# A change to a kernel

A Trainium2 kernel in raw Bass. Each change is traced through the code before it is run; then its result is given, and at the end why.

## The inputs

From the reference program:

~~~python
kernel_name = 'mk_prb_d1_jaxref_r4_4b6281'
~~~

The reference program's inputs, by name, type and shape:

~~~text
L0_attn_hidden_states: float32 [1, 2048, 512]
L0_attn_in_proj_w: float32 [2048, 512]
L0_attn_conv_w: float32 [1024, 4]
L0_attn_conv_b: float32 [1024]
L0_attn_x_proj_w: float32 [64, 1024]
L0_attn_dt_proj_w: float32 [1024, 32]
L0_attn_dt_proj_b: float32 [1024]
L0_attn_A: float32 [1024, 16]
L0_attn_D: float32 [1024]
L0_attn_out_proj_w: float32 [512, 1024]
L0_ffn_gate_w: float32 [64, 512]
L0_ffn_w_gate: float32 [64, 512, 352]
L0_ffn_w_up: float32 [64, 512, 352]
L0_ffn_w_down: float32 [64, 352, 512]
L0_ffn_sw_gate: float32 [512, 704]
L0_ffn_sw_up: float32 [512, 704]
L0_ffn_sw_down: float32 [704, 512]
~~~

## The kernel

This version passes the check below. Parts that the changes do not touch are left out, as marked.

~~~python
from contextlib import ExitStack
import concourse.bass as bass
from concourse import mybir
F32 = mybir.dt.float32
I32 = mybir.dt.int32
U32 = mybir.dt.uint32
F32R = mybir.dt.float32r
ALU = mybir.AluOpType
ACT = mybir.ActivationFunctionType
AX = mybir.AxisListType.X
P = 128
T, H = 2048, 512
KH = H // P
CH = 512
NCH = T // CH
TJ = CH // P
DI, NS, RANK, TAPS = 1024, 16, 32, 4
ND = DI // P
STEPS = NCH * ND
E, TOPK, CAP, I = 64, 6, 64, 352
NP = E // 2
ISH = 704
NI = (ISH + P - 1) // P
ITAIL = ISH - (NI - 1) * P
IK = [(0, 128), (128, 128), (256, 96)]
XS = H + E
ROWS = T + CAP
GS = 2
NG = NS // GS
EPS = 1e-5
HD = P // 2
JD = 4
BTC = JD * NS
# ... lines 34 to 36 left out
NBUF = 4
assert NP == STEPS
def stage1(nc, io, keep):
    with ExitStack() as ctx:
        def sb(name, shape, dt=F32):
            return ctx.enter_context(nc.sbuf_tensor(name, shape, dt))
        def ps(name, shape):
            return ctx.enter_context(nc.psum_tensor(name, shape, F32))
        def sem(name):
            return ctx.enter_context(nc.semaphore(name))
        ssm, ident, gidx, sidx = keep["ssm"], keep["ident"], keep["gidx"], keep["sidx"]
# ... lines 48 to 54 stand in the diff
        cw = sb("conv_w", [P, ND, TAPS])
        cb = sb("conv_b", [P, ND])
        stats = sb("ln_stats", [P, TJ, 6])
        mv = sb("ln_mean_var", [P, TJ, 2])
        vare = sb("ln_var_eps", [P, TJ])
# ... lines 60 to 66 stand in the diff
        sm = sb("exp_sum", [P, TJ])
        rs = sb("exp_rsum", [P, TJ])
        m8 = sb("top8", [P, TJ, 8])
        ix = sb("top8_index", [P, TJ, 8], U32)
        ixf = sb("top8_index_f", [P, TJ, 8])
        eioi = sb("expert_iota_i", [P, TJ, E], I32)
        eio = sb("expert_iota", [P, TJ, E])
        tioi = sb("token_rank_i", [P, NCH * TJ], I32)
# ... lines 75 to 81 stand in the diff
        lst = sb("slot_rank", [E, CAP])
        lt1 = sb("slot_tmp1", [E, CAP])
        lt2 = sb("slot_tmp2", [E, CAP])
        lidx = sb("slot_token", [E, CAP])
        lid2 = sb("slot_token_pairs", [NP, 2 * CAP])
        xr = sb("conv_in", [P, ND, CH + TAPS - 1])
        xt = sb("conv_out", [P, ND, CH])
# ... lines 89 to 95 stand in the diff
        pV = pS[0:E, :]
        pL_gather = pIn[0][:, 0:NP]
        pL_scatter = pIn[1][0:CAP, 0:E]
        s_x, s_w = sem("x_loaded"), sem("weights_loaded")
        s_const, s_ident = sem("constants_set"), sem("identity_set")
        s_var, s_rstd, s_xn = sem("var_ready"), sem("rstd_ready"), sem("xn_ready")
        s_xT, s_xnT = sem("xT_in_psum"), sem("xnT_ready")
        s_lps, s_lT, s_lg = sem("logitsT_in_psum"), sem("logitsT_ready"), sem("logits_in_psum")
        s_sh, s_ex, s_sc = sem("shift_ready"), sem("exp_ready"), sem("scores_ready")
        s_val, s_vps, s_V, s_list = sem("rank_ready"), sem("rankT_in_psum"), sem("rankT_ready"), sem("chunk_searched")
        s_in, s_acc, s_conv, s_xt = sem("in_proj_in_psum"), sem("conv_first_tap"), sem("conv_done"), sem("conv_out_ready")
        s_sps, s_ssm = sem("ssm_in_psum"), sem("ssm_ready")
        s_xns, s_xts, s_bcs = sem("xn_stored"), sem("xt_stored"), sem("bc_stored")
        s_whi, s_wlo, s_xhi, s_xlo = (sem(f"{n}_in_ready") for n in ("w_hi", "w_lo", "x_hi", "x_lo"))
        s_win = [sem(f"w_in_loaded{n}") for n in range(3)]
# ... lines 111 to 117 stand in the diff
        for d in range(2, ND):
# ... lines 119 to 125 stand in the diff
        @block.sync
        def _(sp):
            def load_x(c):
                if c > 0:
                    sp.wait_ge(s_x, 16 * c)
                sp.dma_start(x[:, TJ * c:TJ * c + TJ, :], io["x"][c * CH:(c + 1) * CH, :].rearrange("(j p) h -> p j h", p=P)).then_inc(s_x, 16)
            load_x(0)
            sp.dma_start(wgate[:, :, :], io["w_router"]).then_inc(s_w, 16)
            sp.dma_start(wxp[:, :, :], io["w_x_proj"]).then_inc(s_w, 16)
            sp.dma_start(cw[:, :, :], io["conv_w"]).then_inc(s_w, 16)
            sp.dma_start(cb[:, :], io["conv_b"]).then_inc(s_w, 16)
            for n in range(3):
                sp.dma_start(win[:, w_cut[n]:w_cut[n + 1], :], io["w_in"][:, w_cut[n]:w_cut[n + 1], :]).then_inc(s_win[n], 16)
            for c in range(1, NCH):
# ... lines 140 to 195 stand in the diff
            pool.memset(ident[:, :], 0.0).then_inc(s_ident, 1)
            pool.memset(mhalf[:, :], -0.5).then_inc(s_const, 1)
            pool.wait_ge(s_ident, 1)
            pool.affine_select(out=ident[:, :], in_=ident[:, :], compare_op=ALU.not_equal, fill=1.0, base=0,
                               pattern=[[-1, P]], channel_multiplier=1).then_inc(s_ident, 1)
# ... lines 201 to 213 stand in the diff
            def w_lo(c, n):
                half, d = order[n]
# ... lines 216 to 236 stand in the diff
            dve.memset(V[:, :], 0.0).then_inc(s_dve, 1)
            dve.wait_ge(s_const, 4)
# ... lines 239 to 300 stand in the diff
                chain(dve.reciprocal(rs[:, :], sm[:, :]))
# ... lines 302 to 315 stand in the diff
                                            ixf[:, :, k:k + 1].to_broadcast([P, TJ, E]), ALU.is_equal))
                settled()
                chain(dve.tensor_reduce(chosen[:, :, :].rearrange("p j e -> p (j e)"),
# ... lines 319 to 347 stand in the diff
            dve.tensor_copy(gidx[:, 0:NP], pL_gather).then_inc(s_idx, 1)
            dve.tensor_copy(gidx[:, NP:], pL_gather[:, 0:1]).then_inc(s_idx, 1)
            dve.tensor_copy(sidx[:, 1:], pL_scatter).then_inc(s_idx, 1)
            dve.tensor_copy(sidx[:, 0:1], pL_scatter[:, 0:1]).then_inc(s_idx, 1)
            dve.wait_ge(s_idx, 4)
# ... lines 353 to 489 stand in the diff
def stage2(nc, io, keep):
    with ExitStack() as ctx:
        def sb(name, shape, dt=F32):
            return ctx.enter_context(nc.sbuf_tensor(name, shape, dt))
        def ps(name, shape):
            return ctx.enter_context(nc.psum_tensor(name, shape, F32))
        def sem(name):
            return ctx.enter_context(nc.semaphore(name))
        ident, sel, gidx, sidx = keep["ident"], keep["sel"], keep["gidx"], keep["sidx"]
        diag, Cb, A, Dp, dtb = keep["diag"], keep["C"], keep["A"], keep["D"], keep["dt_b"]
        tile_in, BT, load_C, load_xT = keep["tile_in"], keep["BT"], keep["load_C"], keep["load_xT"]
        wdt, ts, xa = tile_in.wdt, tile_in.ts, tile_in.xa
        s_par, s_xa, s_wdt, s_diag, s_C = keep["s_par"], tile_in.s_xa, tile_in.s_wdt, keep["s_diag"], keep["s_C"]
        wg, wu, s_wg, s_wu = tile_in.wg, tile_in.wu, tile_in.s_wg, tile_in.s_wu
        gb, yo, si = (keep[n] for n in ("gated", "expert_y", "scatter_rows"))
        s_gst, s_sa, s_sb = keep["s_gst"], keep["s_sa"], keep["s_sb"]
        wd = sb("w_down_pair", [P, 2, len(IK), H])
        xs, sz = sb("xt_for_skip", [P, CH]), sb("silu_gate_tile", [P, CH])
# ... lines 508 to 510 left out
        dtxT = sb("dt_x_T", [P, 2, JD * P])
# ... lines 512 to 514 left out
        carry = sb("state_carry", [P, ND + STEPS, NS])
        xg = sb("tokens_of_pair", [P, 2, XS])
        xgT = sb("tokens_T", [P, KH, P])
# ... lines 518 to 537 left out
        s_xTps, s_xT, s_gps, s_ups, s_sg, s_hh, s_hTps, s_hT, s_yps, s_yo = (
# ... lines 539 to 541 left out
        s_past = sem("wait_passed2")
# ... lines 543 to 546 left out
        def _(sp):
            sp.sem_inc(s_gst, 32)
            sp.sem_inc(s_xs, 32)
            def load_wd(i):
                for m, (at, k) in enumerate(IK):
                    sp.dma_start(wd[0:k, :, m, :], io["w_down"][i][:, at:at + k, :].rearrange("a p h -> p a h")).then_inc(s_wd, 16)
# ... lines 553 to 555 left out
            for i in range(STEPS):
# ... lines 557 to 560 left out
                else:
                    sp.sem_inc(s_wdt[i % 2], 32)
# ... lines 563 to 575 left out
                else:
                    sp.sem_inc(s_xa, 16)
                sp.wait_ge(s_g, i + 1)
                sp.dma_start(xs[:, :], io["xt_d"][i]).then_inc(s_xs, 16)
                sp.dma_start(sz[:, :], io["sz_d"][i]).then_inc(s_xs, 16)
# ... lines 581 to 584 left out
                else:
                    sp.dma_start(wu[:, :, :, :].rearrange("p a k i -> p (a k i)"), io["sw_up"]).then_inc(keep["s_w3"], 16)
                sp.wait_ge(s_yps, i + 2)
                load_wd(i + 1)
            sp.wait_ge(s_g, STEPS + 1)
            sp.dma_start(io["g_d"][STEPS], gb[:, 1, :]).then_inc(s_gst, 16)
            sp.wait_ge(s_dtr, 32 * (STEPS + 1))
        @block.gpsimd
        def _(pool):
# ... lines 594 to 596 left out
            pool.iota(si[:, :, :], [[0, 2], [0, 2]], base=T, channel_multiplier=1).then_inc(s_si, 1)
            pool.wait_ge(s_yz, 1)
            for half in range(2):
                own = slice(half * CAP // 2, (half + 1) * CAP // 2)
                pool.dma_start(io["moe_a"][T:ROWS, :][own, :], yo[own, 0, :]).then_inc(s_sa, 16)
                pool.dma_start(io["moe_b"][T:ROWS, :][own, :], yo[own, 0, :]).then_inc(s_sb, 16)
            def gather(n, u):
                pool.tensor_copy(gi[:, u:u + 1], gidx[:, n:n + 1] if isinstance(n, int) else gidx[:, bass.ds(n, 1)]).then_inc(s_gi, 1)
                pool.wait_ge(s_gi, n + 1)
                pool.sem_inc(s_past, 1)
                pool.indirect_dma_start(xg[:, u, :], None, io["xn_d"],
                                        bass.IndirectOffsetOnAxis(ap=gi[:, u:u + 1].bitcast(U32), axis=0)).then_inc(s_xg[u], 16)
            def scatter(n, u, last=False):
# ... lines 610 to 612 left out
                if not last:
                    for a in range(2):
                        at = n + NP * a
# ... lines 616 to 644 left out
        def _(dve):
# ... lines 646 to 662 left out
            def gate(n, u):
# ... lines 664 to 907 left out
def stage3(nc, io, keep):
    with ExitStack() as ctx:
        def sb(name, shape, dt=F32):
            return ctx.enter_context(nc.sbuf_tensor(name, shape, dt))
        def ps(name, shape):
            return ctx.enter_context(nc.psum_tensor(name, shape, F32))
        def sem(name):
            return ctx.enter_context(nc.semaphore(name))
        xT = keep["C"]
        swg, swu = (w[:, :, :, :].rearrange("p a k i -> p (a k i)").rearrange("p (k i) -> p k i", i=ISH)
                    for w in (keep["tile_in"].wg, keep["tile_in"].wu))
# ... lines 919 to 922 left out
        wp = [sb(f"sw_parts_{n}", [P, 2, 2, KH, P], F32R) for n in ("hi", "lo")]
# ... lines 924 to 932 left out
        s_w, s_gc, s_xc = sem("weights3_loaded"), sem("gated_loaded"), sem("residuals_loaded")
        s_gu, s_sg, s_hs, s_o = sem("shared_gu_in_psum"), sem("shared_silu_ready"), sem("shared_h_ready"), sem("out_in_psum")
        s_xhi, s_xlo = sem("x_hi_ready"), sem("x_lo_ready")
        s_whi, s_wlo = sem("shared_w_hi_ready"), sem("shared_w_lo_ready")
        kp = [sb(f"out_parts_{n}", [P, 2, 2, CH], F32R) for n in ("hi", "lo")]
        s_khi, s_klo, s_kused = sem("out_hi_ready"), sem("out_lo_ready"), sem("out_parts_used")
        s_past = sem("wait_passed3")
# ... lines 940 to 945 left out
        rows = [min(P, ISH - m * P) for m in range(NI)]
        NK = ND + NI
        tiles = [(gc[:, d, :], wo[:, d, :], P) for d in range(ND)] + [(hs[0:n, m, :], swd[m][0:n, :], n) for m, n in enumerate(rows)]
# ... lines 949 to 976 left out
        def _(pool):
            pool.sem_inc(s_base, 1)
            def residuals(c):
# ... lines 980 to 982 left out
                own = slice(TJ * c, TJ * c + TJ) if isinstance(c, int) else bass.ds(TJ * c, TJ)
# ... lines 984 to 990 left out
        def _(dve):
# ... lines 992 to 995 left out
            def w_lo(tile, m):
                for a, w in enumerate((swg, swu)):
                    dve.wait_ge(s_whi, 2 * tile + (a + 1))
                    dve.tensor_tensor(wp[1][:, m % 2, a, :, 0:rows[m]], w[:, :, m * P:m * P + rows[m]],
                                      wp[0][:, m % 2, a, :, 0:rows[m]], ALU.subtract).then_inc(s_wlo, 1)
# ... lines 1001 to 1025 left out
        def _(act):
            def x_hi(c):
                own = slice(0, KH) if isinstance(c, int) else bass.ds(KH * c, KH)
# ... lines 1029 to 1034 left out
            def w_hi(m):
                for a, w in enumerate((swg, swu)):
                    act.activation(wp[0][:, m % 2, a, :, 0:rows[m]], w[:, :, m * P:m * P + rows[m]], ACT.Copy).then_inc(s_whi, 1)
            w_hi(0)
            w_hi(1)
            def silus(c):
                for m, n in enumerate(rows):
                    act.wait_ge(s_gu, NI * c + (m + 1))
                    act.wait_ge(s_hs, NI * c + (m + 1))
                    act.activation(sg[0:n, m % 2, :], pG[m % 2][0:n, :], ACT.Silu).then_inc(s_sg, 1)
# ... lines 1045 to 1047 left out
            def k_hi(c, k):
# ... lines 1049 to 1053 left out
                for a, src in enumerate(tiles[k][:2]):
                    act.activation(kp[0][0:tiles[k][2], k % 2, a, :], src, ACT.Copy).then_inc(s_khi, 1)
            act.wait_ge(s_w, 16 * (NI + 1))
            act.wait_ge(keep["s_sa"], 16 * (STEPS + 4))
            act.wait_ge(keep["s_sb"], 16 * (STEPS + 4))
# ... lines 1059 to 1068 left out
        def _(pe):
            pe.sem_inc(s_kused, 2)
            with pe.Fori(0, NCH) as c:
                pe.wait_ge(s_xlo, c + 1)
                pe.sem_inc(s_past, 1)
                for m, n in enumerate(rows):
                    pe.wait_ge(s_wlo, 2 * NI * c + (2 * m + 2))
                    pe.wait_ge(s_hs, NI * c + (m + 1))
                    pe.sem_inc(s_past, 1)
                    for pX, a in ((pG, 0), (pU, 1)):
                        parts = [(w, x, k) for w, x in ((1, xhi), (0, xlo), (0, xhi)) for k in range(KH)]
# ... lines 1080 to 1084 left out
                for k in range(NK):
                    pe.wait_ge(s_klo, 2 * NK * c + (2 * k + 2))
                    pe.sem_inc(s_past, 1)
# ... lines 1088 to 1095 left out
class TileInputs:
    def __init__(self, nc, io, ctx):
        sb = lambda name, shape: ctx.enter_context(nc.sbuf_tensor(name, shape, F32))
        self.io = io
# ... lines 1100 to 1103 left out
        self.wu = sb("w_up_pair", [P, 2, KH, I])
        self.s_wg = ctx.enter_context(nc.semaphore("w_gate_loaded"))
        self.s_wu = ctx.enter_context(nc.semaphore("w_up_loaded"))
        self.s_xa = ctx.enter_context(nc.semaphore("xt_for_dtx_loaded"))
        self.s_wdt = [ctx.enter_context(nc.semaphore(f"dt_operands_loaded{u}")) for u in range(2)]
    def load_xa(self, sp, i):
        sp.dma_start(self.xa[:, :], self.io["xt_d"][i]).then_inc(self.s_xa, 16)
    def load_gate(self, sp, i):
        sp.dma_start(self.wg[:, :, :, :], self.io["w_gate"].rearrange("n a (p k) i -> n p a k i", k=KH)[i]).then_inc(self.s_wg, 16)
    def load_up(self, sp, i):
        sp.dma_start(self.wu[:, :, :, :], self.io["w_up"].rearrange("n a (p k) i -> n p a k i", k=KH)[i]).then_inc(self.s_wu, 16)
    def load_dt(self, sp, i):
        u = i % 2
        sp.dma_start(self.wdt[:, u, :], self.io["w_dt"][i % ND]).then_inc(self.s_wdt[u], 16)
        sp.dma_start(self.ts[:, u, :], self.io["ts_d"][i // ND]).then_inc(self.s_wdt[u], 16)
def layer_kernel(nc, io):
    with ExitStack() as ctx:
        sb = lambda name, shape, dt=F32: ctx.enter_context(nc.sbuf_tensor(name, shape, dt))
        sem = lambda name: ctx.enter_context(nc.semaphore(name))
        keep = {
            "ident": sb("identity", [P, P]),
            "sel": sb("sum_over_parity", [P, HD]),
            "BT": sb("B_by_token", [P, (NCH + 1) * BTC]),
            "gidx": sb("gather_lists", [P, NP + 1], I32),
            "sidx": sb("scatter_lists", [CAP, E + 1], I32),
            "diag": sb("B_diagonals", [P, 2 * ND, CH]),
            "C": sb("C_bcast", [P, 2 * ND, CH]),
            "A": sb("A_par", [P, ND, NS]),
            "D": sb("D_par", [P, 2 * ND]),
            "dt_b": sb("dt_bias", [P, ND + 1]),
            "tile_in": TileInputs(nc, io, ctx),
            "s_sel": sem("sum_weights_set"),
            "s_par": sem("params_loaded"),
# ... lines 1137 to 1144 left out
        def load_C(sp, c, a):
            at, own = ND * (c % 2) + a, slice(c * CH, c * CH + CH)
            for p in range(2):
                row = NS + ND * p + a
                sp.dma_start(keep["C"][p * HD:p * HD + HD, at, :], io["bc_d"][row:row + 1, own].to_broadcast([HD, CH])).then_inc(keep["s_C"], 16)
        def load_xT(sp, c):
# ... lines 1151 to 1157 stand in the diff
            "expert_y": sb("expert_y", [P, 2, H]),
            "scatter_rows": sb("scatter_rows", [CAP, 2, 2], I32),
        })
        stage2(nc, io, keep)
        stage3(nc, io, keep)
def kernel(**inputs):
# ... lines 1164 to 1169 left out
    wdt = np.ascontiguousarray(v["dt_proj_w"].T.reshape(RANK, ND, P).transpose(1, 0, 2))
    col = lambda a: np.ascontiguousarray(a.reshape(ND, P).T)
# ... lines 1172 to 1174 left out
    by_parity = [xpw[:RANK]] + [xpw[RANK + at + p:RANK + at + NS:2] for at in (0, NS) for p in range(2)]
    arrays = {
        "x": v["hidden_states"].reshape(T, H),
        "w_in": tiled(wi.T).reshape(P, KH, 2 * ND, P).transpose(0, 2, 1, 3).reshape(P, 2 * ND, KH * P),
        "conv_w": tiled(v["conv_w"]),
        "conv_b": col(v["conv_b"]),
        "w_x_proj": tiled(np.concatenate(by_parity).T),
        "w_dt": wdt,
        "dt_b": np.concatenate([dtb, dtb[:, :1]], axis=1),
        "A": v["A"].reshape(ND, 2, P // 2, NS // 4, 2, 2).transpose(5, 2, 0, 3, 1, 4).reshape(P, ND, NS),
        "D": np.concatenate([col(v["D"])] * 2, axis=1),
        "w_out": tiled(v["out_proj_w"].T),
        "w_router": tiled(v["gate_w"].T),
# ... lines 1188 to 1193 left out
    io = {k: nc.dram_tensor(f"in_{k}", a.shape, F32, kind="ExternalInput").ap() for k, a in arrays.items()}
# ... lines 1195 to 1197 left out
        io[name] = nc.dram_tensor(name, shape, F32, kind="Internal").ap()
# ... lines 1199 to 1202 left out
~~~

## The check

Each version is built for the chip and then run in the instruction-level simulator with its race detector on. The run must end, and the outputs must be finite and agree with the reference within bounds. A version can fail by a data race, a semaphore race, a deadlock, NaN or inf, wrong values, a read of memory that it has not written, or a refusal by the build. The simulator fills memory that was never written with NaN and refuses most reads of bytes that still belong to an earlier tile. The race detector takes semaphore waits and drains, with what follows from them, as order. Queue order serves between TensorE's matmuls and transposes, except in the row-tile case below; on another engine it does not order a compute instruction's write after an earlier compute instruction's read, whatever the distance. It also counts as data races, when nothing orders them, two engines on one PSUM bank and 32-partition quadrant, reads included; two matmuls from different row tiles of one tiling mode into one bank and quadrant; and two Pool instructions in which different Q7 cores both read or both write the same 16 partitions, the cores being counted from each operand's start partition. A wait on an engine's compute instruction covers its earlier compute instructions. Most reads of SBUF or PSUM bytes last written under another tensor's name are refused, padding included.

## Change 1, to the kernel above

~~~diff
--- before.py
+++ after.py
@@ -48,7 +48,7 @@
         x, win, tile_in = keep["diag"], keep["C"], keep["tile_in"]
         sel, BT, diag = keep["sel"], keep["BT"], keep["diag"]
         wp = [sb(f"w_in_parts_{n}", [P, 2, KH * P], F32R) for n in ("hi", "lo")]
-        xp = [sb(f"xT_parts_{n}", [P, KH, CH], F32R) for n in ("hi", "lo")]
+        xp = [sb(f"xT_parts_{n}", [P, 2, KH, CH], F32R) for n in ("hi", "lo")]
         xnT = sb("xn_T", [P, KH, CH])
         wgate = sb("w_router", [P, KH, E])
         wxp = sb("w_x_proj", [P, ND, E])
@@ -60,7 +60,7 @@
         mhalf = sb("minus_half", [P, TJ])
         rstd = sb("ln_rstd", [P, TJ])
         xs = sb("xn_scores", [P, TJ, XS])
-        lT = sb("logits_T", [E, CH])
+        lT = sb("logits_T", [2 * E, CH // 2])
         mx = sb("logit_max", [P, TJ])
         sh = sb("logit_shift", [P, TJ, E])
         ex = sb("logit_exp", [P, TJ, E])
@@ -75,7 +75,7 @@
         tio = sb("token_rank", [P, NCH * TJ])
         sioi = sb("slot_iota_i", [E, CAP], I32)
         sio = sb("slot_iota", [E, CAP])
-        eq = sb("chosen_k", [P, TOPK, TJ * E])
+        eq = tile_in.wu[:, :, :, :].rearrange("p a k i -> p (a k i)")[:, 0:TOPK * TJ * E].rearrange("p (k n) -> p k n", k=TOPK)
         chosen = sb("chosen", [P, TJ, E])
         val = sb("rank_if_chosen", [P, TJ, E])
         V = sb("rank_candidates", [E, CAP + CH])
@@ -89,7 +89,7 @@
         zero = sb("zeros", [P, XS])
         sz = sb("silu_gate", [P, 2, CH])
         pT = ps("p_xT", [P, KH, CH])
-        pL = ps("p_logits_ssm", [E, CH])
+        pL = ps("p_logits_ssm", [2 * E, CH])
         pIn = [ps(f"p_in{b}", [P, CH]) for b in range(2)]
         pS = ps("p_small", [P, CH])
         lg = pS[:, 0:TJ * E].rearrange("p (j e) -> p j e", j=TJ)
@@ -111,7 +111,6 @@
         s_zps, s_sz, s_szs = sem("gate_in_psum"), sem("silu_gate_ready"), [sem(f"silu_gate_stored{b}") for b in range(2)]
         s_z, s_zd = sem("zeros_set"), sem("zeros_stored")
         s_dve, s_halo = sem("vector_chain"), sem("halo_moved")
-        s_past = sem("wait_passed")
         s_lid, s_lps2, s_idx = sem("lists_ready"), sem("lists_in_psum"), sem("lists_stored")
         s_xTs, s_btps, s_bt = sem("xnT_stored"), sem("BT_in_psum"), sem("BT_ready")
         order = [("x", 0), ("x", 1)]
@@ -119,7 +118,7 @@
             order += [("x", d)] + ([("gate", d - 2)] if d - 2 < ND // 2 else [])
         order += [("gate", d) for d in range(ND // 2, ND)]
         w_cut = (0, ND // 2, ND + ND // 2, 2 * ND)
-        LATE = 2
+        LATE, RSTD_AT, RANKS_AT, RANKS_TURN, X_TURN, PER_CHUNK = 2, 10, 6, 9, 12, (T // P) // (NCH - 1)
         bank = {tile: n % 2 for n, tile in enumerate(order)}
         xn_v = io["xn_d"][0:T, :].rearrange("(c j p) h -> c p j h", p=P, j=TJ)
         block = ctx.enter_context(nc.Block())
@@ -140,56 +139,54 @@
                 load_x(c)
             sp.wait_ge(s_z, 1)
             sp.dma_start(io["xn_d"][T:ROWS, :], zero[0:CAP, :]).then_inc(s_zd, 16)
-            def clear_sums(rows):
+            def clear_sums(n):
+                rows = slice(n * P, (n + 1) * P)
                 sp.dma_start(io["moe_a"][rows, :], zero[:, 0:H]).then_inc(s_zd, 16)
                 sp.dma_start(io["moe_b"][rows, :], zero[:, 0:H]).then_inc(s_zd, 16)
-            per = (T // P) // (NCH - 1)
-            for n in range(per * (NCH - 1), T // P):
-                clear_sums(slice(n * P, (n + 1) * P))
-            for b in range(2):
-                sp.sem_inc(s_szs[b], 16)
-            def chunk(c, last=False):
-                def store_gates(tiles):
-                    for d in tiles:
-                        sp.wait_ge(s_sz, ND * c + (ND + d + 1))
-                        sp.dma_start(io["sz_d"][ND * c + d], sz[:, d % 2, :]).then_inc(s_szs[d % 2], 16)
-                def own(at, n):
-                    return slice(c * CH + at, c * CH + at + n) if last else bass.ds(c * CH + at, n)
+            def store_gates(c, tiles):
+                for d in tiles:
+                    sp.wait_ge(s_sz, ND * c + d + 1)
+                    sp.dma_start(io["sz_d"][ND * c + d], sz[:, d % 2, :]).then_inc(s_szs[d % 2], 16)
+            for c in range(NCH):
                 sp.wait_ge(s_xnT, c + 1)
                 sp.dma_start(io["xnT_d"][c], xnT[:, :, :]).then_inc(s_xTs, 16)
                 sp.wait_ge(s_sc, c + 1)
                 sp.dma_start(xn_v[c], xs[:, :, :]).then_inc(s_xns, 16)
-                store_gates(range(ND // 2))
+                store_gates(c, range(ND // 2))
                 sp.wait_ge(s_xt, ND * c + ND)
                 sp.dma_start(io["xt_d"][0:STEPS].rearrange("(c d) p t -> c p d t", d=ND)[c], xt[:, :, :]).then_inc(s_xts, 16)
-                store_gates(range(ND // 2, ND - LATE))
-                if last:
+                store_gates(c, range(ND // 2, ND - LATE))
+                if c == NCH - 1:
                     for a in range(ND):
                         keep["load_C"](sp, 0, a)
                     tile_in.load_gate(sp, 0)
                     tile_in.load_up(sp, 0)
                 sp.wait_ge(s_ssm, c + 1)
-                sp.dma_start(io["ts_d"][c], ssm[0:RANK, :]).then_inc(s_bcs, 16)
-                sp.dma_start(io["bc_d"][:, own(0, CH)], ssm[RANK:E, :]).then_inc(s_bcs, 16)
-                store_gates(range(ND - LATE, ND))
-            with sp.Fori(0, NCH - 1) as c:
-                chunk(c)
-                for n in range(per):
-                    clear_sums(bass.ds(c * (per * P) + n * P, P))
-            sp.dma_start(keep["A"][:, :, :], io["A"]).then_inc(keep["s_par"], 16)
-            sp.dma_start(keep["D"][:, :], io["D"]).then_inc(keep["s_par"], 16)
-            sp.dma_start(keep["dt_b"][:, :], io["dt_b"]).then_inc(keep["s_par"], 16)
-            tile_in.load_dt(sp, 0)
-            tile_in.load_xa(sp, 0)
-            tile_in.load_dt(sp, 1)
-            chunk(NCH - 1, last=True)
+                for h in range(2):
+                    own = slice(c * CH + h * CH // 2, c * CH + (h + 1) * CH // 2)
+                    sp.dma_start(io["ts_d"][c][:, h * CH // 2:(h + 1) * CH // 2], ssm[E * h:E * h + RANK, :]).then_inc(s_bcs, 16)
+                    sp.dma_start(io["bc_d"][:, own], ssm[E * h + RANK:E * h + E, :]).then_inc(s_bcs, 16)
+                store_gates(c, range(ND - LATE, ND))
+                if c < NCH - 1:
+                    for n in range(c * PER_CHUNK, (c + 1) * PER_CHUNK):
+                        clear_sums(n)
+                if c == 0:
+                    for n in range((NCH - 1) * PER_CHUNK, T // P):
+                        clear_sums(n)
+                if c == NCH - 2:
+                    sp.dma_start(keep["A"][:, :, :], io["A"]).then_inc(keep["s_par"], 16)
+                    sp.dma_start(keep["D"][:, :], io["D"]).then_inc(keep["s_par"], 16)
+                    sp.dma_start(keep["dt_b"][:, :], io["dt_b"]).then_inc(keep["s_par"], 16)
+                    tile_in.load_dt(sp, 0)
+                    tile_in.load_xa(sp, 0)
+                    tile_in.load_dt(sp, 1)
             for b in range(2):
-                sp.wait_ge(s_szs[b], 16 * (STEPS // 2 + 1))
+                sp.wait_ge(s_szs[b], 16 * STEPS // 2)
             sp.wait_ge(s_zd, 16 * (1 + 2 * T // P))
-            sp.wait_ge(s_xns, 16 * (NCH + 1))
-            sp.wait_ge(s_xts, 16 * (NCH + 1))
-            sp.wait_ge(s_xTs, 16 * (NCH + 1))
-            sp.wait_ge(s_bcs, 32 * NCH)
+            sp.wait_ge(s_xns, 16 * NCH)
+            sp.wait_ge(s_xts, 16 * NCH)
+            sp.wait_ge(s_xTs, 16 * NCH)
+            sp.wait_ge(s_bcs, 64 * NCH)
         @block.gpsimd
         def _(pool):
             pool.memset(zero[:, :], 0.0).then_inc(s_z, 1)
@@ -201,13 +198,9 @@
             pool.iota(eioi[:, :, :], [[0, TJ], [1, E]], base=0, channel_multiplier=0).then_inc(s_const, 1)
             pool.iota(tioi[:, :], [[-P, NCH * TJ]], base=T, channel_multiplier=-1).then_inc(s_const, 1)
             pool.iota(sioi[:, :], [[1, CAP]], base=0, channel_multiplier=0).then_inc(s_const, 1)
-            pool.sem_inc(s_xns, 16)
-            pool.sem_inc(s_xts, 16)
-            pool.sem_inc(s_xTs, 16)
             pool.memset(BT[:, NCH * BTC:], 0.0).then_inc(keep["s_sel"], 1)
             pool.wait_ge(s_const, 1)
             pool.wait_ge(s_ident, 2)
-            pool.tensor_tensor(sel[:, :], ident[:, 0:P // 2], ident[:, P // 2:P], ALU.add).then_inc(keep["s_sel"], 1)
             def rstds(c):
                 pool.wait_ge(s_var, c + 1)
                 pool.tensor_tensor(rstd[:, :], vare[:, :], mhalf[:, :], ALU.pow).then_inc(s_rstd, 1)
@@ -216,21 +209,26 @@
                 tile = d if half == "x" else ND + d
                 pool.wait_ge(s_whi, 2 * ND * c + (n + 1))
                 pool.tensor_tensor(wp[1][:, n % 2, :], win[:, tile, :], wp[0][:, n % 2, :], ALU.subtract).then_inc(s_wlo, 1)
-            rstds(0)
-            with pool.Fori(0, NCH - 1) as c:
-                for n in range(2 * ND):
-                    w_lo(c, n)
-                    if n == 2 * ND - 3:
-                        rstds(c + 1)
+            def x_lo(c):
+                pool.wait_ge(s_xhi, c + 1)
+                pool.tensor_tensor(xp[1][:, c % 2, :, :], xnT[:, :, :], xp[0][:, c % 2, :, :], ALU.subtract).then_inc(s_xlo, 1)
             def first_diagonals(k):
-                pool.wait_ge(s_bt, 2)
+                pool.wait_ge(s_bt, 1)
                 pool.wait_ge(s_xn, 2 * TJ)
                 pool.tensor_tensor(diag[:, k, :].rearrange("p (a r) -> p a r", a=ND), sel[:, :].unsqueeze(1).to_broadcast([P, ND, HD]),
                                    BT[:, k * ND:k * ND + ND].unsqueeze(2).to_broadcast([P, ND, HD]), ALU.mult).then_inc(keep["s_diag"], 1)
-            for n in range(2 * ND):
-                w_lo(NCH - 1, n)
-                if 2 <= n < 2 + ND:
-                    first_diagonals(n - 2)
+            rstds(0)
+            pool.tensor_tensor(sel[:, :], ident[:, 0:P // 2], ident[:, P // 2:P], ALU.add).then_inc(keep["s_sel"], 1)
+            pool.wait_ge(keep["s_sel"], 2)
+            for c in range(NCH):
+                for n in range(2 * ND):
+                    w_lo(c, n)
+                    if c < NCH - 1 and n == RSTD_AT:
+                        rstds(c + 1)
+                    if c == NCH - 1 and 2 <= n < 2 + ND:
+                        first_diagonals(n - 2)
+                if c < NCH - 1:
+                    x_lo(c + 1)
         @block.vector
         def _(dve):
             dve.memset(xr[:, :, CH:CH + TAPS - 1], 0.0).then_inc(s_conv, ND)
@@ -239,62 +237,43 @@
             dve.tensor_copy(eio[:, :, :], eioi[:, :, :]).then_inc(s_dve, 1)
             dve.tensor_copy(tio[:, :], tioi[:, :]).then_inc(s_dve, 1)
             dve.tensor_copy(sio[:, :], sioi[:, :]).then_inc(s_dve, 1)
-            PRE, PER = 4, 2 * (CAP // 8) - 1 + TJ + TJ + 1 + 1 + 1 + TJ + TJ + 1 + TOPK + 1 + ND * (TAPS - 2)
-            def search(part, settled, chain, last=False):
-                rounds = range(CAP // 8)[2 * part - 2:2 * part] if part else ()
-                if part == 0:
-                    dve.wait_ge(s_V, NCH + 1 if last else c + 1)
-                    dve.sem_inc(s_past, 1)
-                for r in rounds:
-                    settled(apart=True)
-                    chain(dve.max(lst[:, 8 * r:8 * r + 8], V[:, :]))
-                    settled(apart=True)
-                    if r < CAP // 8 - 1:
-                        chain(dve.match_replace(V[:, :], lst[:, 8 * r:8 * r + 8], V[:, :], -1.0))
-                if part == ND - 3 and not last:
-                    settled()
-                    dve.tensor_copy(V[:, 0:CAP], lst[:, :]).then_inc(s_list, 1)
-            with dve.Fori(0, NCH) as c:
-                done = [0]
-                def chain(ins):
-                    done[0] += 1
-                    return ins.then_inc(s_dve, 1)
-                def settled(apart=False):
-                    dve.wait_ge(s_dve, PER * c + (PRE + done[0]))
-                    if apart:
-                        dve.sem_inc(s_past, 1)
-                settled()
+            done = [4]
+            def chain(ins):
+                done[0] += 1
+                return ins.then_inc(s_dve, 1)
+            def settled():
+                dve.wait_ge(s_dve, done[0])
+            def ln_stats(c):
                 dve.wait_ge(s_x, 16 * c + 16)
                 for j in range(TJ):
-                    chain(dve.bn_stats(stats[:, j, :], x[:, bass.ds(c * TJ + j, 1), :].rearrange("p a h -> p (a h)")))
-                settled(apart=True)
+                    chain(dve.bn_stats(stats[:, j, :], x[:, c * TJ + j, :]))
+                settled()
                 for j in range(TJ):
                     chain(dve.bn_aggr(mv[:, j, :], stats[:, j, :]))
                 settled()
                 dve.tensor_scalar(vare[:, :], mv[:, :, 1], EPS, None, ALU.add).then_inc(s_var, 1)
+            def ln_norm(c):
                 dve.wait_ge(s_rstd, c + 1)
-                dve.wait_ge(s_xns, 16 * c + 16)
+                if c > 0:
+                    dve.wait_ge(s_xns, 16 * c)
                 for j in range(TJ):
-                    dve.tensor_scalar(xs[:, j, 0:H], x[:, bass.ds(c * TJ + j, 1), :].rearrange("p a h -> p (a h)"),
+                    dve.tensor_scalar(xs[:, j, 0:H], x[:, c * TJ + j, :],
                                       mv[:, j, 0:1], rstd[:, j:j + 1], ALU.subtract, ALU.mult).then_inc(s_xn, 1)
-                dve.wait_ge(s_xhi, c + 1)
-                dve.tensor_tensor(xp[1][:, :, :], xnT[:, :, :], xp[0][:, :, :], ALU.subtract).then_inc(s_xlo, 1)
-                def conv(d):
-                    for k in range(TAPS - 1):
-                        if k == 0:
-                            dve.wait_ge(s_acc, ND * c + d + 1)
-                        else:
-                            settled()
-                        ins = dve.scalar_tensor_tensor(xt[:, d, :], xr[:, d, k:k + CH], cw[:, d, k:k + 1],
-                                                       xt[:, d, :], ALU.mult, ALU.add)
-                        ins.then_inc(s_conv, 1) if k == TAPS - 2 else chain(ins)
-                conv(0)
-                conv(1)
-                dve.wait_ge(s_lg, c + 1)
+            def conv(c, d):
+                for k in range(TAPS - 1):
+                    if k == 0:
+                        dve.wait_ge(s_acc, ND * c + d + 1)
+                    else:
+                        settled()
+                    ins = dve.scalar_tensor_tensor(xt[:, d, :], xr[:, d, k:k + CH], cw[:, d, k:k + 1],
+                                                   xt[:, d, :], ALU.mult, ALU.add)
+                    ins.then_inc(s_conv, 1) if k == TAPS - 2 else chain(ins)
+            def softmax_shift(c):
+                dve.wait_ge(s_lg, 2 * c + 2)
                 chain(dve.tensor_reduce(mx[:, :], lg, AX, ALU.max))
                 settled()
                 dve.tensor_tensor(sh[:, :, :], lg, mx[:, :].unsqueeze(2).to_broadcast([P, TJ, E]), ALU.subtract).then_inc(s_sh, 1)
-                conv(2)
+            def scores(c):
                 dve.wait_ge(s_ex, c + 1)
                 chain(dve.tensor_reduce(sm[:, :], ex[:, :, :], AX, ALU.add))
                 settled()
@@ -302,14 +281,14 @@
                 settled()
                 dve.tensor_tensor(xs[:, :, H:XS], ex[:, :, :], rs[:, :].unsqueeze(2).to_broadcast([P, TJ, E]), ALU.mult).then_inc(s_sc, 1)
                 dve.wait_ge(s_sc, c + 1)
-                dve.sem_inc(s_past, 1)
                 for j in range(TJ):
                     chain(dve.max(m8[:, j, :], xs[:, j, H:XS]))
-                settled(apart=True)
+                settled()
                 for j in range(TJ):
                     chain(dve.max_index(ix[:, j, :], m8[:, j, :], xs[:, j, H:XS]))
                 settled()
                 chain(dve.tensor_copy(ixf[:, :, :], ix[:, :, :]))
+            def ranks(c):
                 settled()
                 for k in range(TOPK):
                     chain(dve.tensor_tensor(eq[:, k, :].rearrange("p (j e) -> p j e", j=TJ), eio[:, :, :],
@@ -319,29 +298,48 @@
                                         eq[:, :, :].rearrange("p k n -> p n k"), AX, ALU.add))
                 settled()
                 dve.tensor_tensor(val[:, :, :], chosen[:, :, :],
-                                  tio[:, bass.ds(c * TJ, TJ)].unsqueeze(2).to_broadcast([P, TJ, E]), ALU.mult).then_inc(s_val, 1)
-                search(0, settled, chain)
-                for d in range(3, ND):
-                    conv(d)
-                    search(d - 2, settled, chain)
-                assert done[0] == PER, (done[0], PER)
-            base, n = PRE + PER * NCH, 0
-            def count(ins):
-                nonlocal n
-                n += 1
-                return ins.then_inc(s_dve, 1)
-            def own():
-                dve.wait_ge(s_dve, base + n)
-            own()
-            for part in range(ND - 2):
-                search(part, lambda apart=False: own(), count, last=True)
-            own()
-            dve.tensor_tensor(lt1[:, :], lst[:, :], sio[:, :], ALU.add).then_inc(s_dve, 1)
-            dve.wait_ge(s_dve, base + n + 1)
-            dve.scalar_tensor_tensor(lt2[:, :], lst[:, :], 0.0, lt1[:, :], ALU.is_gt, ALU.mult).then_inc(s_dve, 1)
-            dve.wait_ge(s_dve, base + n + 2)
-            dve.scalar_tensor_tensor(lidx[:, :], sio[:, :], float(T), lt2[:, :], ALU.add, ALU.subtract).then_inc(s_dve, 1)
-            dve.wait_ge(s_dve, base + n + 3)
+                                  tio[:, c * TJ:c * TJ + TJ].unsqueeze(2).to_broadcast([P, TJ, E]), ALU.mult).then_inc(s_val, 1)
+            def search(c, part):
+                if part == 0:
+                    dve.wait_ge(s_V, c + 1)
+                for r in (2 * part, 2 * part + 1):
+                    settled()
+                    chain(dve.max(lst[:, 8 * r:8 * r + 8], V[:, :]))
+                    settled()
+                    if r < CAP // 8 - 1:
+                        chain(dve.match_replace(V[:, :], lst[:, 8 * r:8 * r + 8], V[:, :], -1.0))
+                if part == CAP // 16 - 1 and c < NCH - 1:
+                    settled()
+                    dve.tensor_copy(V[:, 0:CAP], lst[:, :]).then_inc(s_list, 1)
+            settled()
+            ln_stats(0)
+            ln_norm(0)
+            dve.wait_ge(s_xhi, 1)
+            dve.tensor_tensor(xp[1][:, 0, :, :], xnT[:, :, :], xp[0][:, 0, :, :], ALU.subtract).then_inc(s_xlo, 1)
+            for c in range(NCH):
+                conv(c, 0)
+                softmax_shift(c)
+                conv(c, 1)
+                scores(c)
+                conv(c, 2)
+                ranks(c)
+                if c < NCH - 1:
+                    ln_stats(c + 1)
+                conv(c, 3)
+                if c < NCH - 1:
+                    ln_norm(c + 1)
+                conv(c, 4)
+                for part in range(3):
+                    search(c, part)
+                    conv(c, 5 + part)
+                search(c, 3)
+            settled()
+            chain(dve.tensor_tensor(lt1[:, :], lst[:, :], sio[:, :], ALU.add))
+            settled()
+            chain(dve.scalar_tensor_tensor(lt2[:, :], lst[:, :], 0.0, lt1[:, :], ALU.is_gt, ALU.mult))
+            settled()
+            chain(dve.scalar_tensor_tensor(lidx[:, :], sio[:, :], float(T), lt2[:, :], ALU.add, ALU.subtract))
+            settled()
             dve.tensor_copy(lid2[:, 0:CAP], lidx[0:NP, :]).then_inc(s_lid, 1)
             dve.tensor_copy(lid2[:, CAP:2 * CAP], lidx[NP:E, :]).then_inc(s_lid, 1)
             dve.wait_ge(s_lps2, 1)
@@ -353,137 +351,149 @@
         @block.scalar
         def _(act):
             act.wait_ge(s_w, 64)
-            act.sem_inc(s_V, 1)
-            act.sem_inc(s_sz, ND)
-            act.sem_inc(s_bt, 1)
-            def w_hi(n):
-                half, d = order[n % (2 * ND)]
+            def w_hi(c, n):
+                c, n = (c, n) if n < 2 * ND else (c + 1, n - 2 * ND)
+                if c == NCH:
+                    return
+                half, d = order[n]
                 tile = d if half == "x" else ND + d
-                if n < 2 * ND:
+                if c == 0:
                     act.wait_ge(s_win[sum(tile >= w_cut[m] for m in (1, 2))], 16)
-                    act.sem_inc(s_past, 1)
                 act.activation(wp[0][:, n % 2, :], win[:, tile, :], ACT.Copy).then_inc(s_whi, 1)
-            w_hi(0)
-            w_hi(1)
-            def chunk(c, last=False):
+            def take_xT(c):
+                act.wait_ge(s_xT, c + 1)
+                if c > 0:
+                    act.wait_ge(s_xTs, 16 * c)
+                act.activation(xnT[:, :, :], pT[:, :, :], ACT.Copy).then_inc(s_xnT, 1)
+                act.activation(xp[0][:, c % 2, :, :], pT[:, :, :], ACT.Copy).then_inc(s_xhi, 1)
+            def first_tap(c, d):
+                act.wait_ge(s_in, ND * c + (d + 1))
+                w_hi(c, order.index(("x", d)) + 2)
+                act.activation(xr[:, d, TAPS - 1:], pIn[bank["x", d]][:, :], ACT.Copy)
+                act.activation(xt[:, d, :], pIn[bank["x", d]][:, :], ACT.Identity, bias=cb[:, d:d + 1],
+                               scale=cw[:, d, TAPS - 1:TAPS]).then_inc(s_acc, 1)
+            def silu(c, d):
+                act.wait_ge(s_conv, ND * c + (ND + d + 1))
+                act.activation(xt[:, d, :], xt[:, d, :], ACT.Silu).then_inc(s_xt, 1)
+            def silu_gate(c, d):
+                act.wait_ge(s_zps, ND * c + (d + 1))
+                w_hi(c, order.index(("gate", d)) + 2)
+                if ND * c + d >= 2:
+                    act.wait_ge(s_szs[d % 2], 8 * ND * c + 16 * (d // 2))
+                act.activation(sz[:, d % 2, :], pIn[bank["gate", d]][:, :], ACT.Silu).then_inc(s_sz, 1)
+            w_hi(0, 0)
+            w_hi(0, 1)
+            take_xT(0)
+            for c in range(NCH):
                 act.wait_ge(s_conv, ND * c + ND)
                 act.activation(xr[:, :, 0:TAPS - 1], xr[:, :, CH:CH + TAPS - 1], ACT.Copy).then_inc(s_halo, 1)
-                act.wait_ge(s_xT, c + 1)
-                act.wait_ge(s_xTs, 16 * c + 16)
-                act.activation(xnT[:, :, :], pT[:, :, :], ACT.Copy).then_inc(s_xnT, 1)
-                act.activation(xp[0][:, :, :], pT[:, :, :], ACT.Copy).then_inc(s_xhi, 1)
                 act.wait_ge(s_lps, c + 1)
-                act.activation(lT[:, :], pL[:, :], ACT.Copy).then_inc(s_lT, 1)
+                act.activation(lT[:, :], pL[:, 0:CH // 2], ACT.Copy).then_inc(s_lT, 1)
                 act.wait_ge(s_halo, c + 1)
-                act.wait_ge(s_xts, 16 * c + 16)
-                def first_tap(d):
-                    act.wait_ge(s_in, ND * c + (d + 1))
-                    act.sem_inc(s_past, 1)
-                    w_hi(order.index(("x", d)) + 2)
-                    act.activation(xr[:, d, TAPS - 1:], pIn[bank["x", d]][:, :], ACT.Copy)
-                    act.activation(xt[:, d, :], pIn[bank["x", d]][:, :], ACT.Identity, bias=cb[:, d:d + 1],
-                                   scale=cw[:, d, TAPS - 1:TAPS]).then_inc(s_acc, 1)
-                def silu(d):
-                    act.wait_ge(s_conv, ND * c + (ND + d + 1))
-                    act.activation(xt[:, d, :], xt[:, d, :], ACT.Silu).then_inc(s_xt, 1)
-                def silu_gate(d):
-                    act.wait_ge(s_zps, ND * c + (d + 1))
-                    act.sem_inc(s_past, 1)
-                    if not (last and d >= ND - 2):
-                        w_hi(order.index(("gate", d)) + 2)
-                    act.wait_ge(s_szs[d % 2], 8 * ND * c + 16 * (d // 2 + 1))
-                    act.activation(sz[:, d % 2, :], pIn[bank["gate", d]][:, :], ACT.Silu).then_inc(s_sz, 1)
-                first_tap(0)
-                first_tap(1)
+                if c > 0:
+                    act.wait_ge(s_xts, 16 * c)
+                first_tap(c, 0)
+                first_tap(c, 1)
                 for d in range(2, ND):
-                    silu(d - 2)
-                    first_tap(d)
+                    silu(c, d - 2)
+                    first_tap(c, d)
                     if d == 2:
                         act.wait_ge(s_sh, c + 1)
                         act.activation(ex[:, :, :], sh[:, :, :], ACT.Exp).then_inc(s_ex, 1)
                     if d - 2 < ND // 2:
-                        silu_gate(d - 2)
-                silu(ND - 2)
-                silu_gate(ND // 2)
-                silu(ND - 1)
-                silu_gate(ND // 2 + 1)
-                act.wait_ge(s_vps, c + 1)
-                act.wait_ge(s_list, c + 1)
-                act.activation(V[:, CAP:], pV, ACT.Copy).then_inc(s_V, 1)
+                        silu_gate(c, d - 2)
+                    if d == RANKS_AT:
+                        act.wait_ge(s_vps, c + 1)
+                        if c > 0:
+                            act.wait_ge(s_list, c)
+                        act.activation(V[:, CAP:], pV, ACT.Copy).then_inc(s_V, 1)
+                silu(c, ND - 2)
+                silu_gate(c, ND // 2)
+                silu(c, ND - 1)
+                if c < NCH - 1:
+                    take_xT(c + 1)
+                silu_gate(c, ND // 2 + 1)
                 act.wait_ge(s_sps, c + 1)
-                act.activation(ssm[:, :], pL[:, :], ACT.Copy).then_inc(s_ssm, 1)
+                if c > 0:
+                    act.wait_ge(s_bcs, 64 * c)
+                act.activation(ssm[:, :], pL[:, 0:CH // 2], ACT.Copy).then_inc(s_ssm, 1)
                 for d in range(ND - LATE, ND):
-                    silu_gate(d)
+                    silu_gate(c, d)
                 act.wait_ge(s_btps, c + 1)
-                own = slice(c * BTC, c * BTC + BTC) if last else bass.ds(c * BTC, BTC)
-                act.sem_inc(s_past, 1)
-                act.activation(BT[:, own].rearrange("p (j n) -> p j n", j=JD),
+                act.activation(BT[:, c * BTC:c * BTC + BTC].rearrange("p (j n) -> p j n", j=JD),
                                pS[:, 0:JD * E].rearrange("p (j e) -> p j e", j=JD)[:, :, RANK:RANK + NS], ACT.Copy).then_inc(s_bt, 1)
-            with act.Fori(0, NCH - 1) as c:
-                chunk(c)
-            chunk(NCH - 1, last=True)
         @block.tensor
         def _(pe):
             pe.wait_ge(s_ident, 2)
-            with pe.Fori(0, NCH) as c:
+            def turn_x(c):
+                if c > 0:
+                    pe.wait_ge(s_xhi, c)
                 for j in range(TJ):
                     pe.wait_ge(s_xn, TJ * c + (j + 1))
                     for k in range(KH):
                         ins = pe.transpose(pT[:, k, j * P:(j + 1) * P], xs[:, j, k * P:(k + 1) * P], ident[:, :])
                 ins.then_inc(s_xT, 1)
-                pe.wait_ge(s_w, 64)
+            def token_halves(c, w, src, kinds, s_each, s_done):
+                for k in range(kinds):
+                    if s_each is not None:
+                        pe.wait_ge(s_each, kinds * c + (k + 1))
+                    for h in range(2):
+                        ins = pe.matmul(pL[E * h:E * h + E, 0:CH // 2], w[:, k, :], src[:, k, h * CH // 2:(h + 1) * CH // 2],
+                                        start=k == 0, stop=k == kinds - 1, skip_group_check=True)
+                ins.then_inc(s_done, 1)
+            def in_proj(c, n):
+                half, d = order[n]
+                if 2 * ND * c + n >= 2:
+                    was, e = order[n - 2]
+                    pe.wait_ge(s_sz if was == "gate" else s_acc, ND * (c if n >= 2 else c - 1) + (e + 1))
+                pe.wait_ge(s_wlo, 2 * ND * c + (n + 1))
+                parts = [(p, q, k) for p, q in ((1, 0), (0, 1), (0, 0)) for k in range(KH)]
+                for at, (p, q, k) in enumerate(parts):
+                    ins = pe.matmul(pIn[n % 2][:, :], wp[p][:, n % 2, k * P:(k + 1) * P], xp[q][:, c % 2, k, :],
+                                    start=at == 0, stop=at == len(parts) - 1)
+                ins.then_inc(s_in if half == "x" else s_zps, 1)
+            turn_x(0)
+            pe.wait_ge(s_w, 64)
+            for c in range(NCH):
                 pe.wait_ge(s_xnT, c + 1)
-                pe.sem_inc(s_past, 1)
-                for k in range(KH):
-                    ins = pe.matmul(pL[:, :], wgate[:, k, :], xnT[:, k, :], start=k == 0, stop=k == KH - 1)
-                ins.then_inc(s_lps, 1)
-                def in_proj(d, half="x"):
-                    n = order.index((half, d))
-                    was, e = order[n - 2]
-                    if was == "gate":
-                        pe.wait_ge(s_sz, ND * c + (e + 1 if n < 2 else ND + e + 1))
-                    else:
-                        pe.wait_ge(s_acc, ND * c + (e + 1))
-                    pe.wait_ge(s_wlo, 2 * ND * c + (n + 1))
-                    pe.sem_inc(s_past, 1)
-                    parts = [(p, q, k) for p, q in ((1, 0), (0, 1), (0, 0)) for k in range(KH)]
-                    for at, (p, q, k) in enumerate(parts):
-                        ins = pe.matmul(pIn[n % 2][:, :], wp[p][:, n % 2, k * P:(k + 1) * P], xp[q][:, k, :],
-                                        start=at == 0, stop=at == len(parts) - 1)
-                    ins.then_inc(s_in if half == "x" else s_zps, 1)
+                if c > 0:
+                    pe.wait_ge(s_ssm, c)
+                token_halves(c, wgate, xnT, KH, None, s_lps)
                 pe.wait_ge(s_xlo, c + 1)
-                in_proj(0)
-                in_proj(1)
+                in_proj(c, 0)
                 pe.wait_ge(s_lT, c + 1)
-                pe.wait_ge(s_bt, c + 1)
-                pe.sem_inc(s_past, 1)
+                if c > 0:
+                    pe.wait_ge(s_bt, c)
                 for j in range(TJ):
-                    ins = pe.transpose(lg[:, j, :], lT[:, j * P:(j + 1) * P], ident[0:E, 0:E])
-                ins.then_inc(s_lg, 1)
-                for half, d in order[2:-LATE]:
-                    in_proj(d, half)
+                    r = slice(E * (j // 2), E * (j // 2) + E)
+                    ins = pe.transpose(lg[:, j, :], lT[r, (j % 2) * P:(j % 2 + 1) * P], ident[r, r])
+                    if j % 2 == 1:
+                        ins.then_inc(s_lg, 1)
+                        pe.wait_ge(s_lg, 2 * c + j // 2 + 1)
+                for n in range(1, RANKS_TURN):
+                    in_proj(c, n)
                 pe.wait_ge(s_val, c + 1)
-                pe.sem_inc(s_past, 1)
                 for j in range(TJ):
                     ins = pe.transpose(pV[:, j * P:(j + 1) * P], val[:, j, :], ident[:, :])
                 ins.then_inc(s_vps, 1)
-                for d in range(ND):
-                    pe.wait_ge(s_xt, ND * c + (d + 1))
-                    pe.sem_inc(s_past, 1)
-                    ins = pe.matmul(pL[:, :], wxp[:, d, :], xt[:, d, :], start=d == 0, stop=d == ND - 1)
-                ins.then_inc(s_sps, 1)
-                for half, d in order[-LATE:]:
-                    in_proj(d, half)
-                pe.wait_ge(s_V, c + 2)
+                for n in range(RANKS_TURN, X_TURN):
+                    in_proj(c, n)
+                if c < NCH - 1:
+                    turn_x(c + 1)
+                for n in range(X_TURN, 2 * ND - LATE):
+                    in_proj(c, n)
+                token_halves(c, wxp, xt, ND, s_xt, s_sps)
+                for n in range(2 * ND - LATE, 2 * ND):
+                    in_proj(c, n)
+                pe.wait_ge(s_V, c + 1)
                 pe.wait_ge(s_ssm, c + 1)
-                pe.sem_inc(s_past, 1)
                 for j in range(JD):
-                    for half in range(2):
-                        at = half * CH // 2 + j * HD
-                        ins = pe.matmul(pS[HD * half:HD * half + HD, j * E:j * E + E], ssm[:, at:at + HD], ident[0:E, 0:E],
+                    for h in range(2):
+                        r = slice(E * h, E * h + E)
+                        ins = pe.matmul(pS[r, j * E:j * E + E], ssm[r, j * HD:j * HD + HD], ident[r, r],
                                         start=True, stop=True)
                 ins.then_inc(s_btps, 1)
-            pe.wait_ge(s_sz, ND * (NCH + 1))
+            pe.wait_ge(s_sz, ND * NCH)
             pe.wait_ge(s_lid, 2)
             pe.transpose(pL_gather, lid2[:, :], ident[0:NP, 0:NP])
             pe.transpose(pL_scatter, lidx[:, :], ident[0:E, 0:E]).then_inc(s_lps2, 1)
@@ -1151,7 +1161,7 @@
             sp.dma_start(keep["C"][:, KH * c:KH * c + KH, :], io["xnT_d"][c]).then_inc(keep["s_xT3"], 16)
         keep.update(load_C=load_C, load_xT=load_xT)
         with ExitStack() as first:
-            keep["ssm"] = first.enter_context(nc.sbuf_tensor("x_proj_out", [E, CH], F32))
+            keep["ssm"] = first.enter_context(nc.sbuf_tensor("x_proj_out", [2 * E, CH // 2], F32))
             stage1(nc, io, keep)
         keep.update({
             "gated": sb("y_gated", [P, 2, CH]),
~~~

### Trace

1. Hunks in order.
 - `xp` gains a factor of 2. `lT` and `ssm` become [128, 256], and `pL` becomes [128, 512].
 - `eq` becomes a view of `tile_in.wu`.
 - `s_past` goes, and turn constants are added.
 - SP: loops unrolled, halves of `ssm` stored, pre-increments removed.
 - Pool: `x_lo` added, `sel` moved.
 - DVE: new interleaving; layer norm of chunk c+1 runs inside chunk c.
 - ACT: `take_xT(c + 1)` is early, and V is copied at d=6.
 - PE: `turn_x`, `token_halves`, 64-row transposes, and BT from halves.

2. Space, in bytes per partition.
 - Kept tensors: ident, sel, BT and the lists 2440; diag and C 65536; A, D, dt_b 612; wdt, ts, xa 7168 (two of them inferred from their slices); wg and wu 22528. Sum 98284.
 - Stage 1: ssm 1024, wp 8192, xp 32768, xnT 8192, wgate and wxp 3072, conv weights 160, statistics 176, xs 9216, lT 1024, softmax and top-8 2480, iotas 2688, chosen and val 2048, V 2304, slot lists 1536, xr 16480, xt 16384, zero 2304, sz 4096. Sum 114144.
 - Total 212428, against about 212,800. Rounding the odd sizes to 32 bytes adds about 180. It fits with about 200 bytes to spare; exact padding is not printed.

3. Does `eq` collide with `load_up`? It needs 6·256=1536 of 2816 elements. SP issues `tile_in.load_up(sp, 0)` after `sp.wait_ge(s_xt, ND * c + ND)` at c=3. That needs `silu(3,7)`, hence `conv(3,7)`, which DVE issues after `ranks(3)` and its `settled()`. The tensor name is still `wu`, so no foreign-name read occurs.

4. `token_halves`: h=0 writes partitions 0–63 and h=1 writes 64–127 of one bank, with K=128 throughout, so these are column tiles. Do interleaved groups clear each other? By the Trainium skill's PSUM page, `first_mm` clears the bank only in the quadrants written, so quadrants 0–1 and 2–3 are independent. Reuse: logits wait `s_ssm, c`; x_proj follows `pe.wait_ge(s_lT, c + 1)`.

5. The lT transposes for j=0,1 read rows 0–63 and j=2,3 rows 64–127, all writing 128 partitions of `pS`. Different row tiles of one tiling mode in one bank and quadrant need synchronisation. `pe.wait_ge(s_lg, 2 * c + j // 2 + 1)` stands between: for c=0, wait 1 then 2. DVE waits 2c+2. Token mapping: half j//2, column (j%2)·128, which is token 128j. `ident[r, r]` starts on the same partitions as `lT[r]`.

6. BT: h=0 uses rows 0–63 and outputs 0–63; h=1 uses 64–127 for both. Different row tiles write different quadrants. Source `ssm[r, j * HD:...]` is token 256h+64j, as before. Earlier `pS` users are closed: pV by `s_val`, BT by `s_V`, and the next lg by `pe.wait_ge(s_bt, c)`.

7. The ssm store: four DMAs, 64 per chunk. ACT waits `s_bcs, 64 * c` before rewriting; chunk c's stores follow that write, so they cannot fill the count. `load_C(sp,0,a)` at c=3 reads chunk 0's `bc_d`; ACT waited 64 before `s_ssm` became 2, which SP waited for. `ts_d[0]` and `xt_d[0]` close likewise.

8. Removed pre-increments. DVE waits `s_xns, 16 * c` only for c>0; ACT does so for `s_xTs`, `s_xts`. Gate stores: at c=0, d=2 the wait is 16, one store of that buffer; c=1, d=0 gives 64, four stores. Final 16·32//2=256 matches 16 stores. `s_zd`: 1+2·16 DMAs, with PER_CHUNK=5 and block 15 at c=0. `s_V` and `s_list` are rebased consistently.

9. Deadlock for a middle chunk. Order is x0,x1,x2,g0,x3,g1,x4,g2,x5,g3,x6,x7,g4,g5,g6,g7.
 - `ln_norm(c+1)` follows conv 3 and needs `s_rstd`, which Pool gives after `w_lo` n=10. That needs `w_hi(10)`, issued in `first_tap(5)`, after `silu(3)`: conv 3 has been done.
 - PE reaches x5 (n=8) before waiting `s_val`, and `ranks` needs only convs 0–2.
 - V at d=6 needs conv 4 and x6 (n=10); both precede search 0's wait.
 - `turn_x(c+1)` at n=12 needs `ln_norm` and the `s_xhi` of `take_xT(c)`. `take_xT(c+1)` precedes g5; `x_lo(c+1)` follows `w_lo` 15, whose `w_hi` is issued in g5. No cycle.
 - g6 needs g4 stored, which SP does after all `s_xt`; `silu(7)` is already past.

10. `take_xT(c+1)` rewrites xnT. Its readers are the logits matmul, x_lo, and the DMA; x_lo(c) is covered through `s_xlo` and `s_in`, the DMA by `s_xTs`. `xp[...][(c+1)%2]` was last read by chunk c−1's in_proj, finished before. `pT` is rewritten after `s_xhi, c`. `s_xlo` is first incremented by DVE and then by Pool, but Pool's follows `s_xhi` 2, which follows PE passing wait 1, so the wait is not ambiguous. Pool takes F32/F32R subtraction in `w_lo` already, without PSUM.

11. DVE write after read, where queue order does not help.
 - mv and stats: `bn_aggr(c+1)` writes mv after `ln_norm(c)` reads; `s_xn` was consumed by PE and came back through `s_acc`.
 - rstd: Pool writes after `s_var`, a later DVE instruction.
 - ixf, eq, chosen, m8: `settled()` or the `s_V` chain.
 - lst: the copy's `s_list`, ACT, then `s_V`. The last chunk skips the copy, and `settled()` follows.

12. First diagonals write diag rows 0–7, that is x chunks 0–1; `s_xn, 2 * TJ`=8 covers their reads. BT columns 0–63 are chunk 0: `s_bt, 1` now, with no pre-increment. `sel` is closed by `keep["s_sel"], 2`.

13. The riskiest new access is the row-tile switch into `pS`, closed by the `s_lg` wait inside the loop. Next are the tight SBUF sum and the `wu` alias, closed by the byte total and by `s_xt`. No fault has been found, so the forecast is a pass, with the exact allocator margin as the remaining doubt.

Verdict before the run: it passes the check (chance of passing: 83 in 100).

### Result

The version passed the check.

## Why change 1 passed

A near version failed with a data race:

~~~text
PsumBankConflict: PSUM bank conflict (core 0): PE WRITE(p_small) and the earlier PE WRITE(p_small) both use PSUM bank 7, partitions 0-31, and nothing orders them: the earlier instruction is PE instruction #38 and engine PE is only synchronized with PE instructions through #24. PSUM collision: two Tensor Engine matmuls from different row tiles (stationary operands at SBUF partitions 0 and 64, tiling mode 64x128) write the same PSUM bank quadrant (partitions 0-127 and 0-127) without ordering. The PE array runs different row tiles of one tiling mode concurrently; on trn2 this is NRT error 1004 (PSUM_COLLISION) at 4 or more fp32 columns per matmul and silently wrong sums at 1-2 columns.
[cut]
~~~

From that version to this one:

~~~diff
--- before.py
+++ after.py
@@ -270,5 +270,5 @@
                     ins.then_inc(s_conv, 1) if k == TAPS - 2 else chain(ins)
             def softmax_shift(c):
-                dve.wait_ge(s_lg, c + 1)
+                dve.wait_ge(s_lg, 2 * c + 2)
                 chain(dve.tensor_reduce(mx[:, :], lg, AX, ALU.max))
                 settled()
@@ -468,5 +468,7 @@
                     r = slice(E * (j // 2), E * (j // 2) + E)
                     ins = pe.transpose(lg[:, j, :], lT[r, (j % 2) * P:(j % 2 + 1) * P], ident[r, r])
-                ins.then_inc(s_lg, 1)
+                    if j % 2 == 1:
+                        ins.then_inc(s_lg, 1)
+                        pe.wait_ge(s_lg, 2 * c + j // 2 + 1)
                 for n in range(1, RANKS_TURN):
                     in_proj(c, n)
~~~

The place most likely to break was the logits transposes into `pS`. With `lT` now [2 * E, CH // 2], `r = slice(E * (j // 2), E * (j // 2) + E)` gives j=0,1 stationary rows 0–63 and j=2,3 rows 64–127, while every output spans 128 partitions of the one bank behind `lg`. These are two row tiles writing the same bank and quadrants.

The rule is in the message and also in the Trainium skill's PSUM page: TensorE writes from different row tiles of one tiling mode into one bank × quadrant must be synchronised by software.

The line that does so stands inside the loop: `pe.wait_ge(s_lg, 2 * c + j // 2 + 1)`, after an increment at each odd j. For c=0 the wait for 1 sits between j=1 and j=2. DVE's `dve.wait_ge(s_lg, 2 * c + 2)` keeps it waiting for both halves.

The near version incremented `s_lg` once, after the loop, with no wait between halves. Its message names exactly that: `p_small`, bank 7, stationary operands at partitions 0 and 64, tiling mode 64x128, nothing ordering them.

In the kernel before the change all four transposes used `lT[:, j * P:(j + 1) * P]` with `ident[0:E, 0:E]`, one row tile, so queue order sufficed.

The trace in hindsight. The forecast was right. Step 5 decided it: it found the row-tile switch and the wait between the halves, and step 13 named that as the riskiest access.

One step has false words. Step 10 says "Its readers are the logits matmul, x_lo, and the DMA"; DVE also reads `xnT`, in the chunk-0 subtraction into `xp[1][:, 0, :, :]`. The same path through `s_xlo` and `s_in` closes it.

Step 2 guessed sizes of `wdt`, `ts`, `xa` and `wg`, whose lines are all left out (it owns to only two of the first three), and the padding; the pass settles the open space doubt as to the build. The pass settles nothing about the chip.

To carry over. When an operand is folded so that transposes read stationary rows at 0 and at 64 but write the same PSUM bank and quadrants, check for a semaphore wait between the two row tiles; TensorE queue order alone is not enough there.
